# A change to a kernel

A Trainium2 kernel in raw Bass. Each change is traced through the code before it is run; then its result is given, and at the end why.

## The kernel

This version passes the check below. Parts that the changes do not touch are left out, as marked.

~~~python
from contextlib import ExitStack
import concourse.bass as bass
from concourse import mybir
P = 128
F32 = mybir.dt.float32
I32 = mybir.dt.int32
ALU = mybir.AluOpType
ACT = mybir.ActivationFunctionType
AX = mybir.AxisListType.X
UNROLL = 4
RING = 2 * UNROLL
TPG = 8
HALF = TPG // 2
GROUP = TPG * P
ROWS = 104
# ... lines 16 to 25 stand in the diff
        self.u = u
        self.static = isinstance(s, int)
    def block(self, behind, count, first=0):
        if self.static and not 0 <= self.s + self.u - behind < count:
            return None
        return Block(self.s + (self.u - behind), first, self.u - behind)
    def group(self, q, per_step, count, first=0):
        g = self.s * per_step + (self.u * per_step + q)
        if self.static and not 0 <= g < count:
            return None
        return Block(g, first, self.u * per_step + q, RING)
def pipeline(eng, emit, steps, full):
    lo = -(-(full[0] + UNROLL) // UNROLL)
    hi = max(full[1] // UNROLL, lo)
    for s in range(lo * UNROLL):
        emit(At(s - s % UNROLL, s % UNROLL))
    if hi > lo:
        with eng.Fori(lo, hi) as i:
            for u in range(UNROLL):
                emit(At(i * UNROLL, u))
    for s in range(hi * UNROLL, steps):
        emit(At(s - s % UNROLL, s % UNROLL))
def need(eng, sem, value):
    if isinstance(value, int) and value <= 0:
        return
    eng.wait_ge(sem, value)
def build(nc, x, src, dst, edge_type, edge_weight, W_msg, b_msg, W_out, b_out,
          w1, sl1, b1, w2, sl2, b2, out):
    N, D = x.shape
    E = src.shape[0]
    R = w1.shape[0]
    assert D == P
    BLOCKS = -(-N // P)
    NP = BLOCKS * P
    TAIL = N - (BLOCKS - 1) * P
    GROUPS = -(-(-(-E // GROUP)) // RING) * RING
    EXTRA = -(-BLOCKS // RING) * RING
    SLOTS = -(-(GROUPS + EXTRA) // ROWS) * ROWS
    CHUNKS = SLOTS // ROWS
    assert GROUPS == 2 * ROWS and UNROLL % 2 == 0
    LAG = -(-(GROUPS // 2 * P - N) // P) + 1
    PAIR = RING // UNROLL
# ... lines 68 to 70 left out
    with ctx:
        def sb(name, shape, dt=F32):
            return ctx.enter_context(nc.sbuf_tensor(name, shape, dt))
        def sem(name):
            return ctx.enter_context(nc.semaphore(name))
        def ring_sems(name, n):
            return [sem(f"{name}{i}") for i in range(n)]
        msg_table = nc.dram_tensor("msg_table", (N, D), F32, kind="Internal").ap()
        rel_tables = [nc.dram_tensor(f"rel_table{i}", (NP * R, D), F32, kind="Internal").ap()
                      for i in range(2)]
        x1_dram = nc.dram_tensor("x1_dram", (NP, D), F32, kind="Internal").ap()
        agg = sb("agg", [P, NP + P])
        msg_index = sb("msg_index", [P, SLOTS, TPG], I32)
        rel_index = sb("rel_index", [P, SLOTS, TPG], I32)
        place = sb("place", [P, SLOTS, TPG])
        weight = sb("weight", [P, SLOTS, TPG])
        base_row = sb("base_row", [1, SLOTS], I32)
        unfit_sb = sb("unfit_sb", [1, 1], I32)
        ident = sb("ident", [P, P])
        columns = sb("columns", [P, P])
        ones = sb("ones", [P, P])
        eps = sb("eps", [P, 1])
        wm = sb("wm", [P, D])
        wo = sb("wo", [P, D])
        bo = sb("bo", [1, D])
        bm = sb("bm", [P, D])
# ... lines 97 to 100 left out
        rows = sb("rows", [P, RING, TPG, D])
# ... lines 102 to 113 left out
        raws = [[sb(f"raw0_{a}", [P, GROUP], F32 if a == "weight" else I32)
# ... lines 115 to 117 left out
        flt = [sb(f"flt_{a}", [P, GROUP]) for a in ("src", "rel", "place")]
        low = sb("low", [ROWS, CHUNKS])
        beyond = sb("beyond", [ROWS, 2])
        least = sb("least", [ROWS, 2])
        early = sb("early", [ROWS, 2])
        before = sb("before", [P, P])
        quads = rows[0:ROWS, 0:RING // 2, :, :].rearrange("p u t (n f) -> p (u t n) f", f=4)
        sorted_dram = nc.dram_tensor("sorted_edges", (SLOTS * GROUP, 4), F32,
                                     kind="Internal").ap()
# ... lines 127 to 133 left out
        bank = [ctx.enter_context(nc.psum_tensor(f"bank{i}", [P, 512], F32)) for i in range(8)]
        ps_tab = [bank[0], bank[1]]
        ps_edge = [bank[2], bank[3]]
        ps_a = bank[4]
        ps_t = [bank[6], bank[7]]
        ps_sheet = [bank[4], bank[5]]
        ps_columns = bank[5][:, 0:P]
        ps_bm = bank[5][:, P:P + D]
        s_const = sem("s_const")
        s_w = sem("s_w")
        s_raw = [ring_sems(f"s_raw{c}", 4) for c in range(2)]
        class LayoutSems:
            def __init__(self, name):
                self.clear = sem(f"{name}_clear")
                self.dve = sem(f"{name}_dve")
                self.flt = sem(f"{name}_flt")
                self.tr = sem(f"{name}_tr")
                self.te = sem(f"{name}_te")
                self.low = sem(f"{name}_low")
                self.cnt = sem(f"{name}_cnt")
                self.flag = sem(f"{name}_flag")
        lay, lay2 = LayoutSems("lay"), LayoutSems("lay2")
# ... lines 156 to 166 left out
        class NodeSems:
            def __init__(self, name, ln=False, table=False):
                if ln or not table or name == "msg":
                    self.xin = ring_sems(f"{name}_xin", UNROLL)
                    self.xuse = sem(f"{name}_xuse")
                if ln:
                    self.sums = sem(f"{name}_sums")
                    self.a = sem(f"{name}_a")
                    self.bn = sem(f"{name}_bn")
                    self.mv = sem(f"{name}_mv")
                    self.std = sem(f"{name}_std")
                    self.rstd = sem(f"{name}_rstd")
                    self.norm = sem(f"{name}_norm")
                    self.nst = ring_sems(f"{name}_nst", UNROLL)
                if table:
                    self.t = sem(f"{name}_t")
                    self.feat = sem(f"{name}_feat")
                    self.prod = sem(f"{name}_prod")
                    self.tabd = sem(f"{name}_tabd")
                    self.taba = sem(f"{name}_taba")
                    self.agg = sem(f"{name}_agg")
                    self.tst = ring_sems(f"{name}_tst", UNROLL)
        msg_sems = NodeSems("msg", table=True)
        node_sems = [NodeSems("n0", ln=True, table=True), NodeSems("n1", table=True),
                     NodeSems("n2", ln=True)]
        s_cut = sem("s_cut")
        s_pool_turn = sem("s_pool_turn")
        s_dve_turn = sem("s_dve_turn")
        s_zero = sem("s_zero")
        s_spread = sem("s_spread")
        class EdgeSems:
            def __init__(self, name):
                self.index = sem(f"{name}_index")
                self.rows = [ring_sems(f"{name}_rows{k}", 2) for k in range(RING)]
                self.hot = sem(f"{name}_hot")
                self.scaled = sem(f"{name}_scaled")
# ... lines 203 to 209 stand in the diff
        BATCHES = 8
        def load_edges(eng, c):
            if c:
                eng.wait_ge(lay.clear, 1)
            for k, a in enumerate((src, dst, edge_type, edge_weight)):
                left = min(E - c * ROWS * GROUP, ROWS * GROUP)
                full, part = divmod(left, GROUP)
                at, done = c * ROWS * GROUP, 0
                for m in ([full] if full == ROWS else [full // 16 * 16, full % 16]):
                    eng.dma_start(raws[c][k][done:done + m, :],
                                  a[at:at + m * GROUP].rearrange("(p n) -> p n", p=m)
                                  ).then_inc(s_raw[c][k], 16)
                    at, done = at + m * GROUP, done + m
                if part:
                    eng.dma_start(raws[c][k][done:done + 1, 0:part],
                                  a[at:at + part].rearrange("(p n) -> p n", p=1)
                                  ).then_inc(s_raw[c][k], 16)
        def load_sorted(eng):
            for c in range(CHUNKS):
                need(eng, lay2.tr, BATCHES * c)
                eng.dma_start(quads, sorted_dram[c * ROWS * GROUP:(c + 1) * ROWS * GROUP, :]
                              .rearrange("(p n) f -> p n f", p=ROWS)).then_inc(s_quads, 16)
        def dve_layout(sems, chunks, sorted_edges):
            link = [0]
            def linked(ins):
                ins.then_inc(sems.dve, 1)
                link[0] += 1
                nc.vector.wait_ge(sems.dve, link[0])
            if not sorted_edges:
                for k, empty in enumerate((0, int(NO_NODE), 0, 0)):
                    ins = nc.vector.memset(raws[1][k][96:ROWS, :], empty)
# ... lines 241 to 267 stand in the diff
            ins = nc.vector.tensor_copy(base_row[0:1, 0:chunks * ROWS],
                                        bank[0][0:1, 0:chunks * ROWS])
            if not sorted_edges:
                nc.vector.wait_ge(sems.cnt, 1)
                ins = nc.vector.tensor_scalar(unfit_sb[0:1, 0:1], bank[1][0:1, 0:1],
                                              float(E - GROUPS * GROUP), None, ALU.add)
            ins.then_inc(sems.flag, 1)
        def pe_layout(sems, chunks, sorted_edges):
# ... lines 276 to 285 stand in the diff
                            t = h * HALF + j
                            ins = nc.tensor.transpose(bank[batch % 8][:, j * ROWS:(j + 1) * ROWS],
                                                      a[:, t * P:(t + 1) * P],
                                                      ident[0:ROWS, 0:ROWS])
                        ins.then_inc(sems.tr, 1)
                        batch += 1
            need(nc.tensor, sems.te, batch)
            for c in range(chunks):
                ins = nc.tensor.matmul(bank[0][0:1, c * ROWS:(c + 1) * ROWS], low[:, c:c + 1],
                                       ident[0:ROWS, 0:ROWS], start=True, stop=True)
            ins.then_inc(sems.low, 1)
            if not sorted_edges:
                faults = [a[:, c:c + 1] for a in (beyond, early) for c in range(chunks)]
                for i, a in enumerate(faults):
                    ins = nc.tensor.matmul(bank[1][0:1, 0:1], a, ones[0:ROWS, 0:1], start=i == 0,
                                           stop=i == len(faults) - 1)
                ins.then_inc(sems.cnt, 1)
            nc.tensor.wait_ge(sems.flag, 1)
# ... lines 304 to 310 stand in the diff
                            a[:, c * ROWS:(c + 1) * ROWS, h * HALF:(h + 1) * HALF],
                            bank[batch % 8][:, 0:HALF * ROWS].rearrange("p (j g) -> p g j",
                                                                        j=HALF),
                            ACT.Copy).then_inc(sems.te, 1)
                        batch += 1
            nc.scalar.wait_ge(sems.te, batch)
        EP = max(d for d in range(1, P + 1) if E % d == 0)
        TILES = E // EP
        PARTS = -(-TILES // GROUP)
        while TILES % PARTS:
            PARTS += 1
        PT = TILES // PARTS
        def sync_sort(eng):
# ... lines 324 to 328 left out
            for n in range(2 * PARTS):
                need(eng, s_partuse, n)
                for k, a in enumerate((src, dst, edge_type, edge_weight)):
                    a = a.rearrange("(p t) -> p t", p=EP)
                    at = (n % PARTS) * PT
                    eng.dma_start(raw[k][0:EP, 0:PT], a[:, at:at + PT]).then_inc(s_part, 16)
            eng.wait_ge(s_dealt, 16 * TILES)
            load_sorted(eng)
            eng.wait_ge(lay2.tr, BATCHES * CHUNKS)
            eng.wait_ge(s_quads, 16 * CHUNKS)
        def dve_sort():
            v = nc.vector
            links = [0]
            def linked(ins):
                ins.then_inc(s_link, 1)
# ... lines 344 to 349 stand in the diff
            for n in range(2 * PARTS):
                deal = n >= PARTS
                v.wait_ge(s_part, 4 * 16 * (n + 1))
                for k in range(3):
                    ins = v.tensor_copy(flt[k][0:EP, 0:PT], raw[k][0:EP, 0:PT])
                linked(ins)
                linked(v.tensor_scalar(raw[0][0:EP, 0:PT], raw[1][0:EP, 0:PT], P.bit_length() - 1,
                                       None, ALU.logical_shift_right))
                if n == PARTS:
# ... lines 359 to 365 left out
                    v.sem_inc(s_start, 1)
                    v.wait_ge(s_start, 2)
                    linked(v.tensor_copy(sums[0:BLOCKS, 0, :], bank[2][0:BLOCKS, 0:P]))
                    v.sem_inc(s_start, 1)
                    v.wait_ge(s_start, 4)
                    linked(v.tensor_copy(fill[:, :], bank[3][:, 0:BLOCKS]))
                first, each = links[0], 7 if deal else 2
                with v.Fori(0, PT) as t:
                    step = [0]
                    def then(ins):
                        ins.then_inc(s_link, 1)
                        step[0] += 1
                        v.wait_ge(s_link, t * each + (first + step[0]))
# ... lines 379 to 381 left out
                    v.sem_inc(s_member, 1)
                    v.wait_ge(s_ranked, t + (n * PT + 1))
                    if deal:
# ... lines 385 to 394 left out
                        v.sem_inc(s_quad, 1)
# ... lines 396 to 401 left out
                v.sem_inc(s_partuse, 1)
        def pe_sort():
            p = nc.tensor
            for n in range(2 * PARTS):
                if n == PARTS:
# ... lines 407 to 410 left out
                    p.matmul(bank[3][:, 0:BLOCKS], sums[0:BLOCKS, 0, :],
                             before[0:BLOCKS, 0:BLOCKS], start=True, stop=True
                             ).then_inc(s_start, 1)
                with p.Fori(0, PT) as t:
                    p.wait_ge(s_member, t + (n * PT + 1))
                    p.matmul(bank[0][0:EP, 0:BLOCKS], before[0:EP, 0:EP], member[0:EP, :],
                             start=True, stop=True)
                    p.matmul(bank[1][:, 0:BLOCKS], ones[0:EP, :], member[0:EP, :],
# ... lines 419 to 424 stand in the diff
                pass_waits(g, s_pool_turn)
                g.indirect_dma_start(sorted_dram,
                                     bass.IndirectOffsetOnAxis(ap=slot[0:EP, :], axis=0),
                                     quad[0:EP, :], None).then_inc(s_dealt, 16)
        def pass_waits(eng, sem):
            eng.sem_inc(sem, 1)
        def rows_in(st):
            return TAIL if isinstance(st.b, int) and st.b == BLOCKS - 1 else P
        def span(st, n=P):
            if isinstance(st.b, int):
                return slice(st.b * P, st.b * P + n)
            return bass.ds(st.b * P, n)
# ... lines 437 to 448 stand in the diff
                k = step.u * PAIR + q
                last = Block(step.b * PAIR + (q - RING), first, k, RING)
                if isinstance(last.n, int) and last.n < 0:
                    continue
                for h in range(2):
                    nc.scalar.wait_ge(sems.rows[k][h], gathered(last))
            nc.scalar.activation(
                index[:, step.u, :],
                table_index[:, at_index(step.b * PAIR + lead, PAIR), :].rearrange(
                    "p g t -> p (g t)"), ACT.Copy).then_inc(sems.index, 1)
        def act_relu(layer, sems, st):
            if layer:
                return
            for h in range(2):
                nc.scalar.wait_ge(sems.scaled, st.n * 2 + (h + 1))
                v = rows[:, st.u, h * HALF:(h + 1) * HALF, :]
                nc.scalar.activation(v, v, ACT.Relu).then_inc(sems.relu, 1)
        def pool_gather(layer, sems, st, step):
            table = msg_table if layer == 0 else rel_tables[layer - 1]
            q = st.u % PAIR
            if q == 0:
                nc.gpsimd.wait_ge(sems.index, step.n + 1)
            need(nc.gpsimd, sems.prod, st.n - RING + 1)
            pass_waits(nc.gpsimd, s_pool_turn)
            for t in range(TPG):
                nc.gpsimd.indirect_dma_start(
                    rows[:, st.u, t, :], None, table,
# ... lines 476 to 481 stand in the diff
            nc.vector.tensor_tensor(
                out=onehot[:, k, :, :],
                in0=ps_columns.unsqueeze(1).to_broadcast([P, TPG, P]),
                in1=group_cols(place, st, lead).rearrange("p o t -> p (o t)").unsqueeze(2)
                .to_broadcast([P, TPG, P]),
# ... lines 487 to 498 stand in the diff
            k = st.u % 2
            base = nc.vector.value_load(base_row[0:1, at_index(st.b + lead)], min_val=0,
                                        max_val=N)
            nc.vector.wait_ge(sems.prod, st.n + 1)
            need(nc.vector, sems.added, st.n)
            window = agg[:, bass.ds(base, P)]
            nc.vector.tensor_tensor(out=window, in0=window, in1=ps_edge[k][:, 0:P],
                                    op=ALU.add).then_inc(sems.added, 1)
        def pe_group(layer, sems, st):
            k = st.u % 2
            nc.tensor.wait_ge(sems.hot, st.n + 1)
            need(nc.tensor, sems.added, st.n - 1)
            for h in range(2):
                if layer == 0:
                    nc.tensor.wait_ge(sems.relu, st.n * 2 + (h + 1))
                else:
                    nc.tensor.wait_ge(sems.rows[st.u][h], gathered(st))
                for j in range(HALF):
                    t = h * HALF + j
                    ins = nc.tensor.matmul(ps_edge[k][:, 0:P], rows[:, st.u, t, :],
                                           onehot[:, k, t, :], start=t == 0, stop=t == TPG - 1)
            ins.then_inc(sems.prod, 1)
        def edge_step(eng, layer, sems, at, groups, lead, first):
            steps = groups // PAIR
            if eng is nc.scalar:
                if at.static and at.s + at.u == 0:
                    for s in range(IDX_LEAD):
                        act_index(layer, sems, Block(s, first // PAIR, s), lead, first)
                ahead = at.block(-IDX_LEAD, steps, first // PAIR)
                if ahead is not None:
                    act_index(layer, sems, ahead, lead, first)
            for q in range(PAIR):
                st = at.group(q, PAIR, groups, first)
                if eng is nc.vector:
                    if st is not None:
                        dve_group(layer, sems, st, lead)
                    last = at.group(q - 1, PAIR, groups, first)
                    if last is not None:
                        dve_add(sems, last, lead)
                elif st is not None:
                    if eng is nc.scalar:
                        act_relu(layer, sems, st)
                    elif eng is nc.gpsimd:
                        pool_gather(layer, sems, st, at.block(0, steps, first // PAIR))
                    elif eng is nc.tensor:
                        pe_group(layer, sems, st)
        def edge_loop(eng, layer, sems, groups, lead, first):
            steps = groups // PAIR
            pipeline(eng, lambda at: edge_step(eng, layer, sems, at, groups, lead, first),
                     steps + (eng is nc.vector), (1, steps - IDX_LEAD))
        QUAD = 4
        SHEET = QUAD * P
        SHEETS = -(-N // SHEET)
        CUT = (N - (SHEETS - 1) * SHEET) // QUAD
# ... lines 553 to 559 stand in the diff
            r = parts(st)
            runs = [(0, r)] if r % 16 == 0 else [(0, r // 16 * 16), (r // 16 * 16, r)]
            for n, (p0, p1) in enumerate(runs):
                if p0 == p1:
                    continue
                far = dram[at_index(st.b * SHEET + p0 * QUAD, (p1 - p0) * QUAD), :].rearrange(
# ... lines 566 to 569 left out
        def load_sheet(eng, st):
            need(eng, msg_sems.xuse, st.n - UNROLL + 1)
            move_sheet(eng, st, sheet_in, x, True, msg_sems.xin)
        def message_table(eng):
            s = msg_sems
            def emit(at):
                st = at.block(0, SHEETS)
                if eng is nc.sync and st is not None:
                    eng.wait_ge(s.tabd, st.n + 1)
                    move_sheet(eng, st, sheet_out, msg_table, False, s.tst)
                    ahead = at.block(-UNROLL, SHEETS)
                    if ahead is not None:
                        load_sheet(eng, ahead)
                if eng is nc.tensor and st is not None:
                    r = parts(st)
                    eng.wait_ge(s.xin[st.u], loaded(st))
                    if r % 16:
                        eng.wait_ge(s_cut, 16)
                    need(eng, s.feat, st.n - 1)
                    for u in range(QUAD):
                        ins = eng.transpose(ps_t[st.u % 2][:, u * P:u * P + r],
                                            sheet_in[0:r, st.u, u * D:(u + 1) * D],
                                            ident[0:r, 0:r])
                    ins.then_inc(s.xuse, 1)
                if eng is nc.scalar and st is not None:
                    eng.wait_ge(s.xuse, st.n + 1)
                    need(eng, s.prod, st.n - 1)
                    w = slice(0, parts(st))
# ... lines 598 to 603 stand in the diff
                    need(eng, s.tst[st.u], loaded(st) - 16)
                    eng.tensor_copy(sheet_out[0:r, st.u, :], ps_sheet[st.u % 2][0:r, :]
                                    ).then_inc(s.tabd, 1)
                st = at.block(1, SHEETS)
                if eng is nc.tensor and st is not None:
                    r = parts(st)
                    eng.wait_ge(s.feat, st.n + 1)
                    need(eng, s.tabd, st.n - 1)
                    for u in range(QUAD):
                        ins = eng.matmul(ps_sheet[st.u % 2][0:r, u * D:(u + 1) * D],
# ... lines 614 to 622 stand in the diff
        def act_nodes(layer, stage):
            sems = node_sems[layer]
            st = stage(PRODUCTS[layer] + 1) if layer < 2 else None
            if st is not None:
                k = st.u % 2
                nc.scalar.wait_ge(sems.prod, st.n + 1)
                need(nc.scalar, sems.tst[st.u], loaded(st) - 16)
                nc.scalar.activation(tab[:, st.u, H:RD], ps_tab[1][:, :], ACT.Copy
                                     ).then_inc(sems.taba, 1)
                nc.scalar.activation(agg[:, span(st)], ps_t[k][:, P:2 * P], ACT.Identity,
                                     bias=br[layer][:, :]).then_inc(sems.agg, 1)
            st = stage(0)
            if st is not None:
                k = st.u % 2
                if layer == 1:
                    need(nc.scalar, sems.prod, st.n - 1)
                    nc.scalar.activation(feat[:, k, :], agg[:, span(st)], ACT.Relu
                                         ).then_inc(sems.feat, 1)
                else:
                    need(nc.scalar, sems.a, st.n - 1)
# ... lines 643 to 646 left out
            if st is not None:
                k = st.u % 2
                nc.scalar.wait_ge(sems.t, st.n + 1)
                need(nc.scalar, sems.prod, st.n - 1)
# ... lines 651 to 653 left out
            if st is not None and layer != 1:
                k = st.u % 2
                nc.scalar.wait_ge(sems.mv, st.n + 1)
                need(nc.scalar, sems.rstd, st.n - 1)
                nc.scalar.activation(std[:, k, :], mv[:, k, 1:2], ACT.Sqrt, bias=eps[:, :]
                                     ).then_inc(sems.std, 1)
        def pe_nodes(layer, stage):
            sems = node_sems[layer]
            st = stage(0) if layer != 1 else None
            if st is not None:
                k = st.u % 2
                nc.tensor.wait_ge(sems.sums, st.n + 1)
                need(nc.tensor, sems.xuse, st.n)
                if layer == 0:
                    nc.tensor.matmul(ps_a[:, 0:D], sums[:, k, :], wo[:, :], start=True,
                                     stop=False)
                    ins = nc.tensor.matmul(ps_a[:, 0:D], ones[0:1, :], bo[0:1, :],
                                           start=False, stop=True)
                else:
                    ins = nc.tensor.transpose(ps_a[:, 0:D], sums[:, k, :], ident[:, :])
                ins.then_inc(sems.a, 1)
            st = stage(2) if layer == 0 else None
            if st is not None:
                k = st.u % 2
                nc.tensor.wait_ge(sems.norm, st.n + 1)
                need(nc.tensor, sems.feat, st.n - 1)
# ... lines 680 to 693 left out
        def dve_nodes(layer, stage):
            sems = node_sems[layer]
            st = stage(PRODUCTS[layer] + 1) if layer < 2 else None
            if st is not None:
                nc.vector.wait_ge(sems.prod, st.n + 1)
                need(nc.vector, sems.tst[st.u], loaded(st) - 16)
                nc.vector.tensor_copy(tab[:, st.u, 0:H], ps_tab[0][:, :]).then_inc(sems.tabd, 1)
            st = stage(2) if layer != 1 else None
            if st is not None:
# ... lines 703 to 706 left out
                need(nc.vector, sems.nst[st.u], loaded(st) - 16)
                if layer == 0:
                    need(nc.vector, sems.t, st.n - UNROLL + 1)
# ... lines 710 to 713 left out
            if st is not None:
# ... lines 715 to 717 left out
                need(nc.vector, sems.norm, st.n - 1)
                nc.vector.scalar_tensor_tensor(
                    out=y[:, k, :], in0=ps_a[:, 0:D], scalar=0.0, in1=xin[:, st.u, :],
                    op0=ALU.max, op1=ALU.add).then_inc(sems.xuse, 1)
# ... lines 722 to 724 left out
                pass_waits(nc.vector, s_dve_turn)
                nc.vector.bn_aggr(mv[:, k, :], stats[:, k, :]).then_inc(sems.mv, 1)
        def sync_nodes(layer, stage):
            sems = node_sems[layer]
            st = stage(-LOAD_AHEAD) if layer != 1 else None
            if st is not None:
                r = rows_in(st) if layer == 0 else P
                need(nc.sync, sems.xuse, st.n - UNROLL + 1)
# ... lines 733 to 735 left out
            if st is not None:
                nc.sync.wait_ge(sems.tabd, st.n + 1)
                nc.sync.wait_ge(sems.taba, st.n + 1)
                table = rel_tables[layer].rearrange("(n r) d -> n (r d)", r=R)
                nc.sync.dma_start(table[span(st), :], tab[:, st.u, :]).then_inc(sems.tst[st.u], 16)
# ... lines 741 to 747 left out
        def node_step(eng, layer, at, lag):
            run = {nc.scalar: act_nodes, nc.tensor: pe_nodes, nc.vector: dve_nodes,
                   nc.sync: sync_nodes}.get(eng)
            if run is not None:
                run(layer, lambda j: at.block(lag + j, BLOCKS))
        def node_loop(eng, layer):
# ... lines 754 to 773 stand in the diff
        def tables_ready(eng, layer):
            if layer == 0:
                all_stored(eng, msg_sems.tst, SHEETS)
                need(eng, s_cut, 32 if CUT % 16 else 0)
            else:
                all_stored(eng, node_sems[layer - 1].tst)
        def layers(eng, unfit):
            def before_edges(layer):
                if eng is nc.gpsimd:
                    tables_ready(eng, layer)
                if eng is nc.vector and layer:
                    eng.wait_ge(node_sems[layer - 1].agg, BLOCKS)
# ... lines 786 to 790 left out
                    before_edges(layer)
                    before_nodes(layer)
                    fused_loop(eng, layer)
            with eng.If(unfit != 0):
# ... lines 795 to 804 stand in the diff
        def window_check(eng):
            eng.wait_ge(lay.flag, 1)
            return eng.value_load(unfit_sb[0:1, 0:1], min_val=0, max_val=GROUPS * GROUP)
        weights = (
            (wm[:, :], W_msg), (wo[:, :], W_out), (bo[:, :], b_out.unsqueeze(0)),
            (bm[:, :], b_msg.partition_broadcast(P)),
# ... lines 811 to 814 left out
        WEIGHTS = 16 * len(weights)
        @block.sync
        def _(eng):
            load_edges(eng, 0)
# ... lines 819 to 828 stand in the diff
        @block.gpsimd
        def _(eng):
            eng.iota(columns[:, :], [[1, P]], base=0, channel_multiplier=0,
                     allow_small_or_imprecise_dtypes=True)
            eng.iota(least[:, :], [[ROWS * P // 2, IN_ORDER]], base=P // 2 - LAG * P,
                     channel_multiplier=P // 2, allow_small_or_imprecise_dtypes=True)
            eng.memset(ones[:, :], 1.0)
            eng.memset(eps[:, :], LN_EPS)
            eng.memset(ident[:, :], 0.0).then_inc(s_const, 1)
            eng.wait_ge(s_const, 1)
            eng.affine_select(out=ident[:, :], in_=ident[:, :], compare_op=ALU.not_equal,
                              fill=1.0, base=0, pattern=[[-1, P]], channel_multiplier=1)
# ... lines 841 to 847 stand in the diff
            layers(eng, unfit)
        @block.vector
# ... lines 850 to 863 stand in the diff
            eng.tensor_copy(ps_columns, columns[:, :])
            eng.tensor_copy(ps_bm, bm[:, :]).then_inc(s_spread, 1)
            eng.wait_ge(s_spread, 1)
            layers(eng, unfit)
        @block.tensor
# ... lines 869 to 890 stand in the diff
        'L0_gnn_W_out', 'L0_gnn_b_out', 'L1_gnn_w1', 'L1_gnn_sl1', 'L1_gnn_b1', 'L1_gnn_w2',
        'L1_gnn_sl2', 'L1_gnn_b2']
def kernel(**inputs):
    import numpy as _np
# ... lines 895 to 909 left out
~~~

## The check

Each version is built for the chip and then run in the instruction-level simulator with its race detector on. The run must end, and the outputs must be finite and agree with the reference within bounds. A version can fail by a data race, a semaphore race, a deadlock, NaN or inf, wrong values, a read of memory that it has not written, or a refusal by the build. The simulator fills memory that was never written with NaN and refuses most reads of bytes that still belong to an earlier tile.

## Change 1, to the kernel above

~~~diff
--- before.py
+++ after.py
@@ -16,10 +16,11 @@
 NO_NODE = float(1 << 20)
 LN_EPS = 1e-5
 class Block:
-    def __init__(self, b, first, u, ring=UNROLL):
+    def __init__(self, b, first, u, ring=UNROLL, early=0):
         self.b = b
         self.n = b + first
         self.u = u % ring
+        self.early = early
 class At:
     def __init__(self, s, u):
         self.s = s
@@ -203,7 +204,12 @@
                 self.relu = sem(f"{name}_relu")
                 self.prod = sem(f"{name}_prod")
                 self.added = sem(f"{name}_added")
-        edge_main, edge_extra = EdgeSems("e"), EdgeSems("x")
+        edge_main = EdgeSems("e")
+        s_early = ring_sems("s_early", RING)
+        s_turned = sem("s_turned")
+        s_feat = sem("s_feat")
+        s_product = sem("s_product")
+        s_drained = sem("s_drained")
         block = ctx.enter_context(nc.Block())
         IN_ORDER = 2
         LOADS = [1, 3]
@@ -241,27 +247,31 @@
                 ins.then_inc(sems.clear, 1)
             f_src, f_rel, f_place = (a[0:ROWS, :] for a in flt)
             for c in range(chunks):
-                need(nc.vector, sems.tr, BATCHES * c)
                 if sorted_edges:
                     e_src, e_dst, e_type = (quads[:, :, f] for f in range(3))
                     nc.vector.wait_ge(s_quads, 16 * (c + 1))
                 else:
                     e_src, e_dst, e_type = (raws[c][f][0:ROWS, :] for f in range(3))
-                    for k in range(3):
-                        nc.vector.wait_ge(s_raw[c][k], 16 * LOADS[c])
+                    nc.vector.wait_ge(s_raw[c][0], 16 * LOADS[c])
+                need(nc.vector, sems.tr, BATCHES * c - 6)
+                nc.vector.tensor_copy(f_src, e_src).then_inc(sems.flt, 1)
+                if not sorted_edges:
+                    nc.vector.wait_ge(s_raw[c][1], 16 * LOADS[c])
                 linked(nc.vector.tensor_reduce(out=low[:, c:c + 1], in_=e_dst, axis=AX,
                                                op=ALU.min))
                 linked(nc.vector.tensor_scalar(low[:, c:c + 1], low[:, c:c + 1], float(N), None,
                                                ALU.min))
+                need(nc.vector, sems.tr, BATCHES * c - 4)
                 linked(nc.vector.tensor_scalar(f_place, e_dst, low[:, c:c + 1], None,
                                                ALU.subtract))
+                need(nc.vector, sems.tr, BATCHES * c - 2)
                 if not sorted_edges:
-                    linked(nc.vector.tensor_scalar(f_src, f_place, float(P), None, ALU.is_ge))
-                    linked(nc.vector.tensor_reduce(out=beyond[:, c:c + 1], in_=f_src, axis=AX,
+                    linked(nc.vector.tensor_scalar(f_rel, f_place, float(P), None, ALU.is_ge))
+                    linked(nc.vector.tensor_reduce(out=beyond[:, c:c + 1], in_=f_rel, axis=AX,
                                                    op=ALU.add))
                     linked(nc.vector.tensor_tensor(out=early[:, c:c + 1], in0=low[:, c:c + 1],
                                                    in1=least[:, c:c + 1], op=ALU.is_lt))
-                nc.vector.tensor_copy(f_src, e_src)
+                    nc.vector.wait_ge(s_raw[c][2], 16 * LOADS[c])
                 nc.vector.scalar_tensor_tensor(out=f_rel, in0=e_src, scalar=float(R), in1=e_type,
                                                op0=ALU.mult, op1=ALU.add).then_inc(sems.flt, 1)
             nc.vector.wait_ge(sems.low, 1)
@@ -276,10 +286,15 @@
             batch = 0
             for c in range(chunks):
                 e_weight = quads[:, :, 3] if sorted_edges else raws[c][3][0:ROWS, :]
-                nc.tensor.wait_ge(sems.flt, c + 1)
-                if not sorted_edges:
-                    nc.tensor.wait_ge(s_raw[c][3], 16 * LOADS[c])
-                for a in (flt[0][0:ROWS, :], flt[1][0:ROWS, :], flt[2][0:ROWS, :], e_weight):
+                links = 3 if sorted_edges else 6
+                for k, a in enumerate((flt[0][0:ROWS, :], flt[2][0:ROWS, :], flt[1][0:ROWS, :],
+                                       e_weight)):
+                    if k == 1:
+                        nc.tensor.wait_ge(sems.dve, links * c + 3)
+                    elif k < 3:
+                        nc.tensor.wait_ge(sems.flt, 2 * c + (1 if k == 0 else 2))
+                    elif not sorted_edges:
+                        nc.tensor.wait_ge(s_raw[c][3], 16 * LOADS[c])
                     for h in range(2):
                         need(nc.tensor, sems.te, batch - 7)
                         for j in range(HALF):
@@ -304,7 +319,7 @@
         def act_layout(sems, chunks):
             batch = 0
             for c in range(chunks):
-                for a in (msg_index, rel_index, place, weight):
+                for a in (msg_index, place, rel_index, weight):
                     for h in range(2):
                         nc.scalar.wait_ge(sems.tr, batch + 1)
                         nc.scalar.activation(
@@ -344,6 +359,7 @@
                 links[0] += 1
                 v.wait_ge(s_link, links[0])
             v.wait_ge(lay.te, BATCHES * IN_ORDER)
+            v.wait_ge(s_drained, 1)
             linked(v.memset(quads, 0.0))
             v.memset(quads[:, :, 1:2], NO_NODE).then_inc(s_blank, 1)
             linked(v.memset(fill[:, :], 0.0))
@@ -419,6 +435,9 @@
                              start=True, stop=True).then_inc(s_ranked, 1)
         def pool_sort():
             g = nc.gpsimd
+            for u in range(EARLY):
+                g.wait_ge(s_early[u], 16 * TPG)
+            g.sem_inc(s_drained, 1)
             g.wait_ge(s_blanked, 16 * CHUNKS)
             with g.Fori(0, TILES) as t:
                 g.wait_ge(s_quad, t + 1)
@@ -437,12 +456,13 @@
         def loaded(st):
             return (st.n - st.u + UNROLL) * (16 // UNROLL)
         IDX_LEAD = 3
+        EARLY = RING
         def group_cols(a, st, lead):
             return a[:, at_index(st.b + lead), :]
         def at_index(b, size=1):
             return slice(b, b + size) if isinstance(b, int) else bass.ds(b, size)
         def gathered(st):
-            return (st.n - st.u + RING) * (16 * HALF // RING)
+            return (st.n - st.u + RING * (1 - st.early)) * (16 * HALF // RING)
         def act_index(layer, sems, step, lead, first):
             table_index = msg_index if layer == 0 else rel_index
             for q in range(PAIR):
@@ -476,6 +496,51 @@
                     bass.IndirectOffsetOnAxis(
                         ap=index[:, step.u, q * TPG + t:q * TPG + t + 1], axis=0)
                 ).then_inc(sems.rows[st.u][t // HALF], 16)
+        def static_gather(layer, g):
+            u = g % RING
+            table, table_index = ((rel_tables[layer - 1], rel_index) if layer else
+                                  (x if g < EARLY else msg_table, msg_index))
+            n = layer * GROUPS + g
+            need(nc.gpsimd, edge_main.prod, n - RING + 1)
+            pass_waits(nc.gpsimd, s_pool_turn)
+            for t in range(TPG):
+                nc.gpsimd.indirect_dma_start(
+                    rows[:, u, t, :], None, table,
+                    bass.IndirectOffsetOnAxis(ap=table_index[:, g, t:t + 1], axis=0)
+                ).then_inc(s_early[u] if n < EARLY else edge_main.rows[u][t // HALF], 16)
+        def early_gathers():
+            nc.gpsimd.wait_ge(lay.te, 2)
+            for g in range(EARLY):
+                if g == RING // 2:
+                    nc.gpsimd.wait_ge(lay.te, BATCHES * IN_ORDER)
+                    nc.gpsimd.wait_ge(lay.flag, 1)
+                static_gather(0, g)
+        def pe_convert(g):
+            for h in range(2):
+                i = 2 * g + h
+                if h == 0:
+                    nc.tensor.wait_ge(s_early[g], 16 * TPG)
+                need(nc.tensor, s_feat, i - 1)
+                for j in range(HALF):
+                    ins = nc.tensor.transpose(ps_t[h][:, j * P:(j + 1) * P],
+                                              rows[:, g, h * HALF + j, :], ident[:, :])
+                ins.then_inc(s_turned, 1)
+            for h in range(2):
+                i = 2 * g + h
+                nc.tensor.wait_ge(s_feat, i + 1)
+                need(nc.tensor, edge_main.scaled, i - 1)
+                for j in range(HALF):
+                    ins = nc.tensor.matmul(ps_tab[h][:, j * D:(j + 1) * D],
+                                           sheet_feat[:, h, j * P:(j + 1) * P], wm[:, :],
+                                           start=True, stop=True)
+                ins.then_inc(s_product, 1)
+        def act_convert(g):
+            for h in range(2):
+                i = 2 * g + h
+                nc.scalar.wait_ge(s_turned, i + 1)
+                need(nc.scalar, s_product, i - 1)
+                nc.scalar.activation(sheet_feat[:, h, :], ps_t[h][:, :], ACT.Copy
+                                     ).then_inc(s_feat, 1)
         def dve_group(layer, sems, st, lead):
             k = st.u % 2
             need(nc.vector, sems.prod, st.n - 1)
@@ -487,12 +552,18 @@
                 op=ALU.is_equal).then_inc(sems.hot, 1)
             if layer == 0:
                 w = group_cols(weight, st, lead)
+                convert = st.early and st.b < EARLY
                 for h in range(2):
-                    nc.vector.wait_ge(sems.rows[st.u][h], gathered(st))
+                    if convert:
+                        nc.vector.wait_ge(s_product, st.b * 2 + (h + 1))
+                    else:
+                        nc.vector.wait_ge(sems.rows[st.u][h], gathered(st))
                     for j in range(HALF):
                         t = h * HALF + j
+                        product = ps_tab[h][:, j * D:(j + 1) * D]
                         ins = nc.vector.scalar_tensor_tensor(
-                            out=rows[:, st.u, t, :], in0=rows[:, st.u, t, :],
+                            out=rows[:, st.u, t, :],
+                            in0=product if convert else rows[:, st.u, t, :],
                             scalar=w[:, 0, t:t + 1], in1=ps_bm, op0=ALU.mult, op1=ALU.add)
                     ins.then_inc(sems.scaled, 1)
         def dve_add(sems, st, lead):
@@ -553,7 +624,8 @@
         assert N % QUAD == 0
         sheet_in = tab[:, :, 0:QUAD * D]
         sheet_out = tab[:, :, QUAD * D:2 * QUAD * D]
-        sheet_feat = rows[:, 0:2, 0:QUAD, :].rearrange("p k u n -> p k (u n)")
+        sheet_feat = raws[0][0].bitcast(F32).rearrange("p (k n) -> p k n", k=2)
+        ZERO = -(-(NP + P) // SHEETS)
         def parts(st):
             return CUT if isinstance(st.b, int) and st.b == SHEETS - 1 else P
         def move_sheet(eng, st, slot, dram, load, semaphores):
@@ -598,6 +670,9 @@
                     to, of = (a.rearrange("p (u n) -> p u n", u=QUAD)[:, :, w]
                               for a in (sheet_feat[:, st.u % 2, :], ps_t[st.u % 2][:, :]))
                     eng.activation(to, of, ACT.Copy).then_inc(s.feat, 1)
+                    piece = agg[:, st.b * ZERO:min((st.b + 1) * ZERO, NP + P)]
+                    eng.activation(piece, ones[:, 0:1].to_broadcast([P, piece.shape[1]]), ACT.Copy,
+                                   scale=0.0).then_inc(s_zero, 1)
                 if eng is nc.vector and st is not None:
                     r = parts(st)
                     eng.wait_ge(s.prod, st.n + 1)
@@ -614,9 +689,8 @@
                                          sheet_feat[:, st.u % 2, u * P:u * P + r], wm[:, :],
                                          start=True, stop=True)
                     ins.then_inc(s.prod, 1)
-            late = 1 if eng is nc.tensor else 0
-            early = UNROLL if eng is nc.sync else 0
-            pipeline(eng, emit, SHEETS + late, (late, SHEETS - 1 - early))
+            for n in range(SHEETS + (eng is nc.tensor)):
+                emit(At(n - n % UNROLL, n % UNROLL))
         PRODUCTS = (3, 0)
         LAST_STAGE = (4, 1, 2)
         LOAD_AHEAD = 2
@@ -754,20 +828,41 @@
             last = LOAD_AHEAD + LAST_STAGE[layer]
             pipeline(eng, lambda at: node_step(eng, layer, at, LOAD_AHEAD), BLOCKS + last,
                      (last, BLOCKS - 1))
+        def fused_edges(eng, layer, step):
+            first = layer * GROUPS
+            for q in range(PAIR):
+                g = step * PAIR + q
+                st = Block(g, first, g, RING, 1) if g < GROUPS else None
+                if eng is nc.gpsimd:
+                    if layer or g >= EARLY:
+                        static_gather(layer, g)
+                elif eng is nc.vector:
+                    if st is not None:
+                        dve_group(layer, edge_main, st, 0)
+                    if 0 < g <= GROUPS:
+                        dve_add(edge_main, Block(g - 1, first, g - 1, RING), 0)
+                elif st is None:
+                    continue
+                elif eng is nc.tensor:
+                    if layer == 0 and g == 0:
+                        pe_convert(0)
+                    if layer == 0 and g + 1 < EARLY:
+                        pe_convert(g + 1)
+                    pe_group(layer, edge_main, st)
+                elif eng is nc.scalar:
+                    if layer == 0 and g == 0:
+                        act_convert(0)
+                    if layer == 0 and g + 1 < EARLY:
+                        act_convert(g + 1)
+                    act_relu(layer, edge_main, st)
         def fused_loop(eng, layer):
-            def emit(at):
-                edge_step(eng, layer, edge_main, at, GROUPS, 0, layer * GROUPS)
-                if eng is nc.scalar:
-                    st = at.block(LAG, BLOCKS)
-                    if st is not None:
-                        done = at.s * 2 + (at.u * 2 + 1)
-                        if at.static:
-                            done = min(done, GROUPS)
-                        eng.wait_ge(edge_main.added, done + layer * GROUPS)
-                node_step(eng, layer, at, LAG)
             steps = GROUPS // PAIR if eng is nc.gpsimd else BLOCKS + LAG + LAST_STAGE[layer]
             for s in range(steps):
-                emit(At(s - s % UNROLL, s % UNROLL))
+                at = At(s - s % UNROLL, s % UNROLL)
+                fused_edges(eng, layer, s)
+                if eng is nc.scalar and at.block(LAG, BLOCKS) is not None:
+                    eng.wait_ge(edge_main.added, min(s * PAIR + 1, GROUPS) + layer * GROUPS)
+                node_step(eng, layer, at, LAG)
         def all_stored(eng, ring, blocks=BLOCKS):
             for u in range(UNROLL):
                 eng.wait_ge(ring[u], 16 * len(range(u, blocks, UNROLL)))
@@ -795,10 +890,11 @@
                 for layer in range(3):
                     before_edges(layer)
                     if eng is not nc.sync:
-                        edge_loop(eng, layer, edge_main, GROUPS, 0, layer * GROUPS)
-                        eng.wait_ge(edge_main.added, (layer + 1) * GROUPS)
-                        edge_loop(eng, layer, edge_extra, EXTRA, GROUPS, layer * EXTRA)
-                        eng.wait_ge(edge_extra.added, (layer + 1) * EXTRA)
+                        first = layer * (GROUPS + EXTRA)
+                        edge_loop(eng, layer, edge_main, GROUPS, 0, first)
+                        eng.wait_ge(edge_main.added, first + GROUPS)
+                        edge_loop(eng, layer, edge_main, EXTRA, GROUPS, first + GROUPS)
+                        eng.wait_ge(edge_main.added, first + GROUPS + EXTRA)
                     before_nodes(layer)
                     if eng is not nc.gpsimd:
                         node_loop(eng, layer)
@@ -819,10 +915,10 @@
             load_edges(eng, 1)
             for b in range(UNROLL):
                 load_sheet(eng, Block(b, 0, b))
+            message_table(eng)
             unfit = window_check(eng)
             with eng.If(unfit != 0):
                 sync_sort(eng)
-            message_table(eng)
             layers(eng, unfit)
             for ring in (node_sems[0].tst, node_sems[0].nst, node_sems[1].tst, node_sems[2].nst):
                 all_stored(eng, ring)
@@ -841,7 +937,7 @@
             eng.affine_select(out=before[:, :], in_=ones[:, :], compare_op=ALU.is_ge,
                               fill=0.0, base=-1, pattern=[[1, P]], channel_multiplier=-1
                               ).then_inc(s_const, 1)
-            eng.memset(agg[:, :], 0.0).then_inc(s_zero, 1)
+            early_gathers()
             unfit = window_check(eng)
             with eng.If(unfit != 0):
                 pool_sort()
@@ -850,14 +946,14 @@
         def _(eng):
             eng.wait_ge(s_const, 2)
             dve_layout(lay, IN_ORDER, False)
+            message_table(eng)
             unfit = window_check(eng)
             with eng.If(unfit != 0):
                 dve_sort()
                 dve_layout(lay2, CHUNKS, True)
                 eng.wait_ge(lay2.te, BATCHES * CHUNKS)
                 eng.wait_ge(lay2.flag, 1)
-            message_table(eng)
-            eng.wait_ge(s_zero, 1)
+            eng.wait_ge(s_zero, SHEETS)
             eng.wait_ge(lay.te, BATCHES * IN_ORDER)
             eng.wait_ge(s_w, WEIGHTS)
             eng.wait_ge(msg_sems.tabd, SHEETS)
@@ -869,22 +965,22 @@
         def _(eng):
             eng.wait_ge(s_const, 2)
             pe_layout(lay, IN_ORDER, False)
+            message_table(eng)
             unfit = window_check(eng)
             with eng.If(unfit != 0):
                 pe_sort()
                 pe_layout(lay2, CHUNKS, True)
             eng.wait_ge(s_w, WEIGHTS)
-            message_table(eng)
             layers(eng, unfit)
         @block.scalar
         def _(eng):
             for to, a in weights:
                 eng.dma_start(to, a).then_inc(s_w, 16)
             act_layout(lay, IN_ORDER)
+            message_table(eng)
             unfit = window_check(eng)
             with eng.If(unfit != 0):
                 act_layout(lay2, CHUNKS)
-            message_table(eng)
             eng.wait_ge(s_w, WEIGHTS)
             layers(eng, unfit)
 _INS = ['x', 'src', 'dst', 'edge_type_8', 'edge_weight', 'L0_gnn_W_msg', 'L0_gnn_b_msg',
~~~

### Trace

1. Hunks in order.
 - `Block` gains `early`; `edge_extra` goes, and `s_early`, `s_turned`, `s_feat`, `s_product` and `s_drained` arrive.
 - `dve_layout`, `pe_layout`, `act_layout`: finer waits, array order src, place, rel, weight.
 - `dve_sort`/`pool_sort`: an `s_drained` handshake. `gathered` uses `early`; `EARLY = RING` = 8.
 - New `static_gather`, `early_gathers`, `pe_convert`, `act_convert` (`rows`, banks 6/7, banks 0/1, `sheet_feat`).
 - `dve_group`: `in0` may be `product` in `ps_tab`.
 - `sheet_feat` moves from `rows` to `raws[0][0]`; `agg` is zeroed by ACT in pieces (`s_zero`).
 - `message_table` is unrolled; the unfit path uses only `edge_main`.
 - `message_table` moves before `window_check` on four engines; the Pool memset of `agg` becomes `early_gathers()`.

2. Layout semaphore counts. Per chunk `flt` rises twice, so PE waits `2c+1` for src and `2c+2` for rel. With raw edges the `linked` calls are reduce, min, place, is_ge, beyond, early: 6, and place is the third, matching `6c+3`. With sorted edges there are 3, and place is again third. `tr` batches per chunk are src 0-1, place 2-3, rel 4-5, weight 6-7. At c=1 the overwrite of `f_src` needs tr 8-6=2, of `f_place` 4, of `f_rel` 6. The is_ge result now goes into `f_rel` after the wait for 6. These agree.

3. Early gathers. `lay.te >= 2` means batches 0 and 1, so `msg_index` for slots 0..103 is written; groups 0..3 read slots 0..3. Do the `rows` slots alias layout buffers? The definition of `raws[1]` is left out. Before g=4 Pool waits for `lay.te` 16 and `lay.flag`, which follow the layout's reads. Slots 0..3 alias `quads`; whether they alias anything else cannot be seen. The table for g<8 is `x`, an input, so no store needs awaiting.

4. Gather counts. For n<8, eight DMAs add 128 to `s_early[u]`, and the waiters ask for 16*8=128. For n=8, u=0, four DMAs per half add 64, and `gathered` with early=1 gives (8-0)*8=64. For layer 1, g=0, n=208, u=0: prior gathers counted on that slot's `edge_main.rows` are 25 and this is the 26th, n/8=26, 26*64=1664; `gathered` gives 208*8=1664. Slot reuse asks `prod >= n-7`, so n=8 waits for group 0's product. Consistent.

5. `sheet_feat` in `raws[0][0]`. It is 1024 int32 per partition, two halves of 512 floats. Its last layout reader is `tensor_copy(f_src, e_src)` at c=0, which raises `flt`; PE waits on that and raises `tr`; ACT waits for `tr` in `act_layout` before it reaches `message_table`. The write is therefore ordered behind the read. At `act_convert(0)` ACT waits for `s_turned`, raised by a PE transpose queued after the table's matmuls, and MATMULs complete in program order, so the last table reads are over.

6. Banks in the conversion. `ps_t[h]` rewritten at i=2 needs `s_feat >= 1`, the read of i=0. `ps_tab[h]` at i=2 needs `scaled >= 1`, the DVE read of i=0. Banks 0/1 were last read by DVE before `lay.flag`, which PE awaited. In program order PE emits `pe_convert(0)`, `pe_convert(1)`, `pe_group(0)`. `pe_convert(1)` needs scaled 1 and 2, which DVE produces from products 1 and 2 without waiting for `prod` of group 0. DVE reaches group 1 before `dve_add` of group 0, and group 1's `hot` only needs `prod` 0. `pe_convert(2)` needs scaled up to 4, which group 1 supplies from products 3 and 4. No cycle appears.

7. `agg` zeroing. `ZERO` is the ceiling of (NP+P)/SHEETS, so SHEETS pieces cover the width; whether the last would start past the end needs N, not shown. The value is 0.0 times `ones`, which Pool wrote with `s_const`; ACT gets there through PE's `s_const` wait and `tr`. DVE waits `s_zero >= SHEETS` before it adds. Covered.

8. Operands of the new `dve_group` form. `in0=product` is `ps_tab[h]`, bank 0 or 1; `in1=ps_bm` is `bank[5][:, P:P + D]`. Both tensor inputs are in PSUM. The Trainium skill's PSUM page says a VectorE instruction may take at most one tensor input from PSUM, and that the chip reads the second as zeros without reporting an error. In the old form `in0` was `rows` in SBUF. For groups 0..7 the bias `b_msg` would then be lost on the chip. Whether the builder refuses this or the simulator models it is not stated, so it is a real fault of uncertain form here.

9. `message_table` moved: which waits went with it? On the tensor queue the old order was `eng.wait_ge(s_w, WEIGHTS)`, then `message_table(eng)`. Now it is `pe_layout(lay, IN_ORDER, False)`, `message_table(eng)`, `unfit = window_check(eng)`, the branch, and only then `eng.wait_ge(s_w, WEIGHTS)`. Inside, PE issues `eng.matmul(ps_sheet[...], sheet_feat[...], wm[:, :], ...)`. `wm` is the first entry of `weights`, loaded by ACT's `eng.dma_start(to, a).then_inc(s_w, 16)`.

10. Does another chain carry the arrival of `wm` to PE? Before that matmul PE waits on `s_const`, `lay.flt`, `lay.dve`, `s_raw`, `lay.te`, `lay.flag`, `xin`, `s_cut`, `feat`, `tabd`. `feat` comes from ACT, which issued the weight DMAs, but ACT's own `s_w` wait stands after its `message_table`. DVE's stands after its table as well. Pool shows none before `early_gathers()`, and none of its signals is on PE's path other than `s_const`. `s_raw` and `xin` belong to Sync's loads. The unprinted lines of `move_sheet` run on Sync; no printed line there touches `s_w`.

11. Could issue order stand in? ACT issued the DMA long before it raised `feat`, but issue is not completion: the skill's DMA page makes the full completion count the only ordering an author has. At the first sheet, PE's matmul with `feat >= 1` reads `wm` while the DMA write is joined to nothing. In time the data has probably landed; for a detector the write and the read are unordered. Every sheet's matmul has this.

12. Unfit branch. `first = layer * (GROUPS + EXTRA)` keeps `edge_main` counts contiguous, and `gathered` with early=0 starts from 64, since early gathers used their own semaphores. `s_drained` holds the blanking of `quads` until the early gathers landed. Nothing adverse.

13. Ranking. The `wm` read without an `s_w` wait occurs in `message_table`, before any `dve_group` runs, and exists on every schedule. The two PSUM operands come later at run time, though a builder check could meet them earlier. The forecast is a data race on `wm` between ACT's weight load and PE's table matmul, with a refusal or wrong values from step 8 as the alternatives.

Verdict before the run: it fails with a data race (chance of passing: 8 in 100).

### Result

The version was refused by the build.

~~~text
AssertionError: scalar_tensor_tensor: in0 and in1 cannot both be in PSUM; an instruction reads at most one non-scalar input from PSUM (copy one to SBUF first)
  line 888, in layers: fused_loop(eng, layer)
  line 862, in fused_loop: fused_edges(eng, layer, s)
  line 841, in fused_edges: dve_group(layer, edge_main, st, 0)
  line 564, in dve_group: ins = nc.vector.scalar_tensor_tensor(
~~~

## Trying a fix

Step 8 already found the refused operands: `in0=product` lies in `ps_tab[h]` and `in1=ps_bm` in bank 5, and the assertion at line 564 of `dve_group` names exactly that pair. `bm` holds the same bias in SBUF. Steps 9 to 11 also hold: `wm` needs its `s_w` wait before PE's table.

~~~diff
--- before.py
+++ after.py
@@ -565,5 +565,6 @@
                             out=rows[:, st.u, t, :],
                             in0=product if convert else rows[:, st.u, t, :],
-                            scalar=w[:, 0, t:t + 1], in1=ps_bm, op0=ALU.mult, op1=ALU.add)
+                            scalar=w[:, 0, t:t + 1], in1=bm[:, :] if convert else ps_bm,
+                            op0=ALU.mult, op1=ALU.add)
                     ins.then_inc(sems.scaled, 1)
         def dve_add(sems, st, lead):
@@ -966,4 +967,5 @@
             eng.wait_ge(s_const, 2)
             pe_layout(lay, IN_ORDER, False)
+            eng.wait_ge(s_w, WEIGHTS)
             message_table(eng)
             unfit = window_check(eng)
@@ -971,5 +973,4 @@
                 pe_sort()
                 pe_layout(lay2, CHUNKS, True)
-            eng.wait_ge(s_w, WEIGHTS)
             layers(eng, unfit)
         @block.scalar
~~~

Converted groups now read one PSUM tensor and `bm`, whose load DVE awaits before `layers`; other groups keep `ps_bm`. The moved PE wait orders every read of `wm` behind ACT's loads, which wait for nothing, so it adds no cycle. No semaphore count or memory total changes. The refusal came before simulation, so a fault in the slot aliases of left-out lines or in the conversion's waits may still show; the traced counts agree, so a pass is more likely. Chance of passing: 72 in 100.

The patched version passed the check.

The run confirms that the patched version builds and passes in the simulator; it was not run on a chip. Giving converted groups `bm[:, :]` cures the refusal. No run tested the moved `s_w` wait alone, so the race on `wm` is argued from code, not proven. That wait asks for all `WEIGHTS` and stands before the sheet transposes, which do not read `wm`, so their overlap with the weight loads is given up. No other place to mend shows.

## Why change 1 failed

The rule that decides the case is the one in the message, and the PSUM page of the Trainium skill gives the same limit for VectorE: one non-scalar input from PSUM. Before the change `in0` was `rows[:, st.u, t, :]` in SBUF, which made `ps_bm` legal, and groups from 8 on still use that form.

The rule for `wm` is that a DMA's data is ordered behind its full completion count, not behind its issue. Before the change PE's `eng.wait_ge(s_w, WEIGHTS)` stood ahead of `message_table(eng)`.

On a chip. The build refuses this version, so no program exists and nothing reaches a chip.

The trace in hindsight. Step 8 found the pair, both banks and the rule, but left open whether the builder enforces it. Step 13 then ranked a simulator race above it, although it admitted that a builder check could come earlier. No printed line shows the assertion; what the code did show is that both operands are fixed when `dve_group` is emitted, and the check's description says that each version is built before it is run. A possible refusal therefore precedes any race.

Steps 9 to 11 name a second fault, which the code bears out. The patched version lacks it, since the wait again stands ahead of `message_table(eng)`. No run shows whether the detector would have reported the race.

Step 5 is wrong that `tensor_copy(f_src, e_src)` is the last layout reader of `raws[0][0]`: the `scalar_tensor_tensor` that fills `f_rel` at c=0 reads `in0=e_src` later. Its conclusion stands, since that instruction also raises `flt`, PE waits for `2 * c + 2` before the rel transposes, and ACT waits for their `tr` before `message_table`.

To carry over. When a change moves one tensor input of a VectorE instruction from SBUF to PSUM, check where its other tensor input lies. Rank an illegal operand pair ahead of a race, because the build comes before the run.
